# A change to a kernel

A Trainium2 kernel in raw Bass. Each change is traced through the code before it is run; then its result is given, and at the end why.

## The inputs

From the reference program:

~~~python
kernel_name = 'mk_gnn_resnorm_d2_gnn_r8_f81ab7'
~~~

The reference program's inputs, by name, type and shape:

~~~text
x: float32 [6250, 256]
src: int32 [106250]
dst: int32 [106250]
edge_weight: float32 [106250]
edge_weight_n2: float32 [106250]
L0_gnn_batch_ptr: int32 [65]
L0_gnn_W_rel: float32 [256, 256]
L0_gnn_b_rel: float32 [256]
L0_gnn_W_root: float32 [256, 256]
L0_gnn_ln1_w: float32 [256]
L0_gnn_ln1_b: float32 [256]
L0_gnn_W1: float32 [256, 256]
L0_gnn_b1: float32 [256]
L0_gnn_ln2_w: float32 [256]
L0_gnn_ln2_b: float32 [256]
L0_gnn_W2: float32 [256, 256]
L0_gnn_b2: float32 [256]
L1_gnn_gamma: float32 [256]
L1_gnn_beta: float32 [256]
L1_gnn_W_in: float32 [256, 256]
L1_gnn_b_in: float32 [256]
L1_gnn_W_out: float32 [256, 256]
L1_gnn_b_out: float32 [256]
L1_gnn_W_x2i: float32 [512, 512]
L1_gnn_b_x2i: float32 [512]
L1_gnn_W_h2h: float32 [256, 512]
~~~

## The kernel

This version passes the check below. Parts that the changes do not touch are left out, as marked.

~~~python
import concourse.bass as bass
from concourse import mybir
from contextlib import ExitStack
F32 = mybir.dt.float32
I32 = mybir.dt.int32
ALU = mybir.AluOpType
ACT = mybir.ActivationFunctionType
AX = mybir.AxisListType
ENG = mybir.EngineType
N = 6250
E = 106250
D = 256
P = 128
EPS = 1e-5
NB = -(-N // P)
NP = NB * P
LAST = N - (NB - 1) * P
UN = 8
NC = -(-E // (P * 2 * UN)) * 2 * UN
NS = -(-(NC + NB - 1) // (2 * UN)) * 2 * UN
IT = NS // (2 * UN)
TJ = -(-(NS + 12) // P)
TW = TJ * P
F = 3
AW = D + 2
KT = D // P
RING = 4
HOTS = 8
LAG = 6
AHEAD = 12
SG = 4
NR = NS + 16
BW = 56
assert BW >= IT >= NB
def build(nc, a, out):
    ctx = ExitStack()
    with ctx:
        def sb(name, shape, dt=F32):
            return ctx.enter_context(nc.sbuf_tensor(name, shape, dt))
        sems = []
        def sem(name):
            s = ctx.enter_context(nc.semaphore(name))
            sems.append(s)
            return s
        y_dram = nc.dram_tensor("y_nodes", (NP, D), F32, kind="Internal").ap()
        part_dram = nc.dram_tensor("gate_parts", (NP, 2 * D), F32, kind="Internal").ap()
        list_dram = {k: nc.dram_tensor(f"{k}_list", (P * NS, F), I32, kind="Internal").ap() for k in ("dst", "src")}
        steps_dram = {k: nc.dram_tensor(f"{k}_steps", (2 * TJ, P), I32, kind="Internal").ap() for k in ("dst", "src")}
        acc_a = sb("acc_a", [P, NB * AW])
        acc_b = sb("acc_b", [P, NB * AW])
        rec_a = sb("rec_a", [P, NR, F], I32)
        rec_b = sb("rec_b", [P, NR, F], I32)
        gath = sb("gath", [P, 2 * UN * (D + 1)])
        g_row = gath[:, :].rearrange("p (s d) -> p s d", d=D + 1)
# ... lines 55 to 58 left out
        rank_p = ranks[:, 0:NC]
        pos_i = ranks[:, NC:2 * NC].bitcast(I32)
        pos_s = sb("pos_s", [P, 2, UN], I32)
        sc_s = sb("sc_s", [P, 2, UN, F], I32)
        tab = {"dst": sb("tab_dst", [1, 2 * TW], I32),
               "src": sb("tab_src", [1, TW], I32)}
        stp = sb("stp", [P, 16])
        step_n = sb("step_n", [P, TW])
        stp_i = sb("stp_i", [2 * TJ, P], I32)
        node_i = sb("node_i", [P, P], I32)
        node_f = sb("node_f", [P, P])
        blk_i = sb("blk_i", [P, BW], I32)
        blk_f = sb("blk_f", [P, BW])
        blk_n = sb("blk_n", [P, BW])
        t_i = sb("t_i", [P, TJ], I32)
        t_f = sb("t_f", [P, TJ])
        ones = sb("ones", [P, P])
        ident = sb("ident", [P, P])
        ltri = sb("ltri", [P, P])
        cnt = sb("cnt", [P, BW])
        off = {k: sb(f"off_{k}", [P, BW]) for k in ("dst", "src")}
        tw = sb("tw", [P, 12, BW])
        twi = sb("twi", [P, BW], I32)
        ge = sb("ge", [P, TJ, NB - 1])
        bad = sb("bad", [P, 1])
        flag = sb("flag", [P, 1])
        flag_i = sb("flag_i", [P, 1], I32)
        wP, wQ, w2T = (sb(n, [P, KT, D]) for n in ("wP", "wQ", "w2T"))
        b1w, b2w, wh = (sb(n, [P, KT, 2 * D]) for n in ("b1w", "b2w", "wh"))
        rows = sb("rows", [P, 5, D])
        cb = sb("cb", [P, D])
        b1row = acc_a[:, 20 * D:21 * D]
        st_row = sb("st_row", [P, 2, D])
        gb = sb("gb", [P, 2, KT])
        stc = sb("stc", [P, 2, KT])
        bio = sb("bio", [P, 2, KT])
        brl = sb("brl", [P, KT])
        brb = sb("brb", [P, KT, P])
        sel3 = sb("sel3", [P, 5, KT, 3])
        one3 = sb("one3", [1, 3])
        r3 = sb("r3", [3, 2 * D])
# ... lines 100 to 108 left out
        wk = acc_b[:, :]
        src_i = wk[:, 0:NC].bitcast(I32)
        dst_i = wk[:, NC:2 * NC].bitcast(I32)
        dnx_i = wk[:, 2 * NC:3 * NC].bitcast(I32)
        w_f = wk[:, 3 * NC:4 * NC]
        w2_f = wk[:, 4 * NC:5 * NC]
        src_rec = wk[:, 5 * NC:8 * NC].bitcast(I32).rearrange("p (c f) -> p c f", f=F)
        blk = {"dst": wk[:, 8 * NC:9 * NC], "src": wk[:, 9 * NC:10 * NC]}
        mask = wk[:, 10 * NC:11 * NC]
        scan = wk[:, 11 * NC:12 * NC]
        shr = wk[:, 12 * NC:13 * NC].bitcast(I32)
        bx = wk[0:1, 13 * NC:13 * NC + 2 * D]
        raw = acc_a[:, 0:20 * D]
        wrel, wroot, w1T = (raw[:, k * 512:(k + 1) * 512].rearrange("p (t n) -> p t n", t=KT) for k in range(3))
        winT, woutT = (raw[:, (3 + k) * 512:(4 + k) * 512].rearrange("p (t n) -> p t n", t=KT) for k in range(2))
        wx = raw[:, 5 * 512:9 * 512].rearrange("p (t n) -> p t n", t=2 * KT)
# ... lines 125 to 131 left out
        part = gd[:, 8:16, :].rearrange("p (s g) d -> p s (g d)", g=2)
# ... lines 133 to 135 left out
        s2T, oo, fo = (rs[:, 2 * k:2 * k + 2, :] for k in range(3))
        dd = rs[:, 6, :]
        r3T = oneh[0:3, 0:2, :]
        spr = gath[:, 0:TJ * P].rearrange("p (j n) -> p j n", j=TJ)
        spread = [gd[:, q, :].rearrange("p (t n) -> p t n", t=KT) for q in range(2)]
        ps = [ctx.enter_context(nc.psum_tensor(f"ps{k}", [P, 512], F32)) for k in range(8)]
        s_in = sem("edges_loaded")
        s_wt = sem("weights_loaded")
        s_io = sem("iotas_made")
        s_cst = sem("constants_made")
        s_dve = sem("vector_chain")
        s_dead = sem("dead_lists_written")
        s_cnt = sem("counts_ready")
        s_tot = sem("totals_ready")
        s_tr = sem("tables_to_transpose")
        s_trd = sem("tables_transposed")
        s_tbi = sem("tables_in_rows")
        s_tbs = sem("tables_stored")
        s_tbl = sem("tables_loaded")
        s_spr = sem("step_blocks_spread")
        s_sprd = sem("step_blocks_in_psum")
        s_flag = sem("flag_ready")
        s_flt = sem("flag_summed")
        s_pos = {k: sem(f"{k}_positions_ready") for k in ("dst", "src")}
        s_stg = {k: sem(f"{k}_scatter_staged") for k in ("dst", "src")}
        s_sct = {k: [sem(f"{k}_scattered{h}") for h in range(2)] for k in ("dst", "src")}
        s_rel = {k: sem(f"{k}_list_loaded") for k in ("dst", "src")}
        s_fw = sem("fused_weights_in_psum")
        s_fwc = sem("fused_weights_copied")
        s_az = sem("sums_zeroed")
        s_rec = sem("records_staged")
# ... lines 167 to 172 left out
        C_MSG, C_MM, C_ADD = 2 * UN, RING, RING
# ... lines 174 to 197 left out
        def lists():
            return {"dst": (rec_a, 0), "src": (src_rec, 1)}
# ... lines 200 to 216 left out
        def p_load(sp, t):
            sp.dma_start(p_y, y_dram[bass.ds(t * P, P), :]).then_inc(d["p_y_loaded"], 16)
# ... lines 219 to 223 left out
        def f_load(sp, t, q):
            sp.dma_start(yt[:, q, :], y_dram[bass.ds(t * P, P), :]).then_inc(d[f"f_loaded{q}"], 16)
            sp.dma_start(part[:, q, :], part_dram[bass.ds(t * P, P), :]).then_inc(d[f"f_loaded{q}"], 16)
        def out_store(sp, t, h):
            sp.wait_ge(d["f_out"], t + 1)
            sp.dma_start(out[bass.ds(t * P, P), :], fo[:, h, :]).then_inc(d[f"out_stored{h}"], 16)
        @block.sync
        def _(sp):
            for t, v in ((dst_i, a["dst_pc"]), (dnx_i, a["dnx_pc"]), (src_i, a["src_pc"]), (w_f, a["w_pc"]), (w2_f, a["w2_pc"])):
                sp.dma_start(t, v).then_inc(s_in, 16)
            sp.wait_ge(s_io, 2)
            for k in ("dst", "src"):
                sp.dma_start(list_dram[k].rearrange("(p c) f -> p (c f)", p=P),
                             rec_b[:, 0:NS, :].rearrange("p c f -> p (c f)")).then_inc(s_dead, 16)
            for n, k in enumerate(("dst", "src")):
                sp.wait_ge(s_tbi, n + 1)
                sp.dma_start(steps_dram[k], stp_i[:, :]).then_inc(s_tbs, 16)
                sp.wait_ge(s_tbs, 16 * n + 16)
                sp.dma_start(tab[k][:, :], (steps_dram[k] if k == "dst" else steps_dram[k][TJ:2 * TJ, :]).rearrange("a b -> (a b)")[None, :]).then_inc(s_tbl, 16)
            sp.wait_ge(s_flag, 1)
            uns = sp.value_load(flag_i[0:1, 0:1], min_val=0, max_val=1)
            with sp.If(uns > 0):
# ... lines 246 to 286 left out
            def body(i):
                for h in range(2):
                    c = 2 * UN * i + UN * h
                    ge_(pool, s_sct[k][h], 16 * UN * i)
                    nc.gpsimd.tensor_copy(sc_s[:, h, :, :], src[:, bass.ds(c, UN), :]).then_inc(s_stg[k], 1)
                    nc.gpsimd.tensor_copy(pos_s[:, h, :], pos_i[:, bass.ds(c, UN)]).then_inc(s_stg[k], 1)
                    wait_apart(pool, s_stg[k], 4 * i + 2 * h + 2)
                    for j in range(UN):
                        nc.gpsimd.indirect_dma_start(
                            out=list_dram[k], out_offset=bass.IndirectOffsetOnAxis(ap=pos_s[:, h, j:j + 1], axis=0),
                            in_=sc_s[:, h, j, :], in_offset=None).then_inc(s_sct[k][h], 16)
# ... lines 298 to 314 left out
        def _(pool):
# ... lines 316 to 334 left out
            nc.gpsimd.memset(one3[0:1, :], 0.0)
            nc.gpsimd.memset(epsc[:, :], EPS)
            nc.gpsimd.memset(mhalf[:, :], -0.5).then_inc(s_cst, 1)
            pool.wait_ge(s_flag, 1)
            uns = pool.value_load(flag_i[0:1, 0:1], min_val=0, max_val=1)
            with pool.If(uns > 0):
                scatter_pool(pool, "dst")
            gather_pool(pool, a["x"], 0)
            scatter_pool(pool, "src")
            pool.wait_ge(d["y_stored0"], 16 * ((NB + 1) // 2))
            pool.wait_ge(d["y_stored1"], 16 * (NB // 2))
            pool.wait_ge(s_gdt, 1)
# ... lines 347 to 371 left out
        def scale_act(act, phase, first=0, end=IT, extra=None):
            with act.Fori(first, end) as i:
                for s in range(2 * UN):
                    t = 2 * UN * i + s
                    act.wait_ge(s_gat[s], 16 * (IT * phase) + 16 * i + 16)
                    act.wait_ge(s_mm, phase * NS + t + 1)
                    nc.scalar.activation(msg[:, s % RING, 0:D + 1], g_row[:, s, :], ACT.Copy,
                                         scale=rec_s[:, s // UN, s % UN, 2:3].bitcast(F32)).then_inc(s_msg, 1)
                    if extra is not None:
                        extra(i, s)
        @block.scalar
        def _(act):
            raw_loads = [
# ... lines 385 to 391 left out
                (wh[:, :, :], a["W_h2h"].rearrange("(t p) n -> p t n", p=P)),
                (brl[:, :], a["b_rel"]), (bio[:, 0, :], a["b_in"]), (bio[:, 1, :], a["b_out"]),
                (gb[:, 0, :], a["gamma"]), (gb[:, 1, :], a["beta"]), (bx[0:1, :], a["b_x2i"]),
                (b1row, a["b1"].broadcast_to((P, D)))]
            for k, n in enumerate(("ln1_w", "ln1_b", "ln2_w", "ln2_b", "b2")):
                raw_loads.append((rows[:, k, :], a[n].broadcast_to((P, D))))
            for t, v in raw_loads:
                act.dma_start(t, v).then_inc(s_wt, 16)
            scale_act(act, 0)
            def a_tile(t, h):
                act.wait_ge(d["rc_ready"], t + 1)
                act.wait_ge(d["agg_transposed"], t + 1)
                nc.scalar.activation(aggS[:, h, :], acc_a[:, bass.ds(t * AW, D)], ACT.Copy,
                                     scale=rsd[:, h:h + 1]).then_inc(d["agg_scaled"], 1)
                act.wait_ge(d["agg_transposed"], t + 3)
                act.wait_ge(d["z1_ready"], t + 1)
                nc.scalar.copy(aggT[:, h, :], ps[0][:, 0:D]).then_inc(d["aggT_copied"], 1)
                act.wait_ge(d["z1_stats"], t + 1)
                nc.scalar.activation(rsd[:, 2 + h:3 + h], mv[:, h, 1:2], ACT.Sqrt, bias=epsc[:, 0:1]).then_inc(d["z1_std"], 1)
# ... lines 411 to 476 left out
        def steps_pe(pe, phase, first=0, end=IT, extra=None):
            with pe.Fori(first, end) as i:
                for s in range(2 * UN):
                    t = 2 * UN * i + s
                    pe.wait_ge(s_oh, phase * (NS + LAG) + t + 1)
                    pe.wait_ge(s_msg, C_MSG + phase * NS + t + 1)
                    pe.wait_ge(s_add, phase * NS + t + 1)
                    nc.tensor.matmul(ps[s % RING][:, 0:AW], oneh[:, s % HOTS, :], msg[:, s % RING, :],
                                     start=True, stop=True).then_inc(s_mm, 1)
                    if extra is not None:
                        extra(i, s)
        @block.tensor
        def _(pe):
            pe.wait_ge(s_cst, 1)
            def totals(n):
                pe.wait_ge(s_cnt, n + 1)
                nc.tensor.matmul(ps[6][:, 0:BW], ones[:, :], cnt[:, :], start=True, stop=True)
                nc.tensor.matmul(ps[6][:, 64:64 + BW], ltri[:, :], cnt[:, :], start=True, stop=True).then_inc(s_tot, 1)
                if n == 0:
                    pe.wait_ge(s_flt, 1)
                    nc.tensor.matmul(ps[6][:, 128:129], ones[:, :], bad[:, :], start=True, stop=True).then_inc(s_tot, 1)
                pe.wait_ge(s_tr, n + 1)
                nc.tensor.transpose(ps[7][0:2 * TJ, 0:P], stp[:, 0:2 * TJ], ident[:, :]).then_inc(s_trd, 1)
                if n == 0:
                    pe.wait_ge(s_spr, 1)
                    for j in range(TJ):
                        last = nc.tensor.matmul(ps[j // 4][:, j % 4 * P:(j % 4 + 1) * P], spr[:, j, :], ident[:, :], start=True, stop=True)
                    last.then_inc(s_sprd, 1)
            totals(0)
            pe.wait_ge(s_wt, 16 * 20)
            pe.wait_ge(s_fwc, 1)
            for lhs, k0 in ((wrel, 0), (wroot, 1)):
                for m in range(KT):
                    for k in range(KT):
                        last = nc.tensor.matmul(ps[k0][:, m * D:(m + 1) * D], lhs[:, k, m * P:(m + 1) * P], w1T[:, k, :],
                                                start=(k == 0), stop=(k == KT - 1))
                last.then_inc(s_fw, 1)
            for k in range(KT):
                last = nc.tensor.matmul(ps[2][:, 0:D], brb[:, k, :], w1T[:, k, :], start=(k == 0), stop=(k == KT - 1))
            last.then_inc(s_fw, 1)
            n = 1
            for q, lhs in enumerate((winT, woutT)):
                for m in range(KT):
                    bank = 3 + (2 * q + m) % 2
                    if 2 * q + m >= 2:
                        pe.wait_ge(s_fwc, 4 + 2 * q + m - 1)
                    for k in range(KT):
                        last = nc.tensor.matmul(ps[bank][:, :], lhs[:, k, m * P:(m + 1) * P], wx[:, q * KT + k, :],
                                                start=(k == 0), stop=(k == KT - 1))
                    last.then_inc(s_fw, 1)
            for q in range(2):
                for k in range(KT):
                    nc.tensor.matmul(ps[5][0:3, :], sel3[:, q, k, :], wx[:, q * KT + k, :], start=(q == 0 and k == 0), stop=False)
            nc.tensor.matmul(ps[5][0:3, :], one3[0:1, :], bx[0:1, :], start=False, stop=True).then_inc(s_fw, 1)
            totals(1)
            pe.wait_ge(s_az, 1)
            steps_pe(pe, 0)
            def a_tile(t, h):
                pe.wait_ge(d["agg_scaled"], t + 1)
                pe.wait_ge(d["aggT_copied"], t + 1)
                for k in range(KT):
                    last = nc.tensor.transpose(ps[0][:, k * P:(k + 1) * P], aggS[:, h, k * P:(k + 1) * P], ident[:, :])
                last.then_inc(d["agg_transposed"], 1)
                pe.wait_ge(d[f"xs_loaded{h}"], 16 * t + (16 if h else 32))
                pe.wait_ge(d["aggT_copied"], t + 2)
                pe.wait_ge(d["z1_stats"], t)
                for k in range(KT):
                    nc.tensor.matmul(ps[1][:, 0:D], xT[:, h, k * P:(k + 1) * P], wQ[:, k, :], start=(k == 0), stop=False)
                for k in range(KT):
                    last = nc.tensor.matmul(ps[1][:, 0:D], aggT[:, h, k * P:(k + 1) * P], wP[:, k, :], start=False, stop=(k == KT - 1))
                last.then_inc(d["z1_ready"], 1)
# ... lines 548 to 631 left out
        def _(dve):
            v = nc.vector
            chain = [0, 0]
            def link(ins, apart=False):
                chain[0] += 1
                ins.then_inc(s_dve, 1)
                if apart:
                    wait_apart(dve, s_dve, chain[1] + chain[0])
                else:
                    dve.wait_ge(s_dve, chain[1] + chain[0])
# ... lines 642 to 644 left out
                def start(self, i):
                    self.at = chain[0]
                    chain[1] = i * self.per
                def end(self):
                    assert chain[0] - self.at == self.per, (chain[0] - self.at)
                    chain[0] = self.at + self.n * self.per
                    chain[1] = 0
            for s, c in ((s_msg, C_MSG), (s_mm, C_MM), (s_add, C_ADD), (d["agg_transposed"], 2),
# ... lines 653 to 655 left out
                dve.sem_inc(s, c)
            dve.wait_ge(s_cst, 1)
            v.tensor_copy(node_f[:, :], node_i[:, :])
            v.tensor_copy(blk_f[:, :], blk_i[:, :])
            v.tensor_copy(t_f[:, :], t_i[:, :])
            v.memset(cnt[:, :], 0.0)
            v.memset(off["dst"][:, :], 0.0)
            v.memset(off["src"][:, :], 0.0)
            v.memset(stp[:, :], 0.0)
            v.memset(tw[:, :, :], 0.0)
            v.memset(rank_p, 0.0)
            link(v.memset(one3[0:1, 2:3], 1.0))
            link(v.tensor_scalar(blk_n[:, :], blk_f[:, :], float(P), None, ALU.mult))
            dve.wait_ge(s_in, 80)
            def records(k, key_i, row_i, wt):
                r = lists()[k][0]
                link(v.tensor_copy(r[:, 0:NC, 0], row_i))
                if k == "dst":
                    link(v.tensor_copy(r[:, 0:NC, 1].bitcast(F32), key_i))
                else:
                    link(v.tensor_single_scalar(shr, key_i, P - 1, ALU.bitwise_and))
                    link(v.tensor_copy(r[:, 0:NC, 1].bitcast(F32), shr))
                link(v.tensor_copy(r[:, 0:NC, 2].bitcast(F32), wt))
                link(v.tensor_single_scalar(shr, key_i, 7, ALU.arith_shift_right))
                link(v.tensor_copy(blk[k], shr))
            def counts(k):
                lp = looped(NB, 1)
                with dve.Fori(0, NB) as b:
                    lp.start(b)
                    link(v.tensor_scalar(mask, blk[k], blk_f[:, bass.ds(b, 1)], None, ALU.is_equal, ALU.add,
                                         accum_out=cnt[:, bass.ds(b, 1)]))
                    lp.end()
            def shifted(o, x):
                link(v.tensor_copy(twi[:, :], x))
                link(v.tensor_single_scalar(twi[:, :], twi[:, :], 7, ALU.arith_shift_right))
                link(v.tensor_copy(o, twi[:, :]))
            def step_tables(k, n):
                T = lambda q: tw[:, q, :]
# ... lines 694 to 726 left out
                    link(v.tensor_scalar(stp[:, 0:TJ], stp[:, 0:TJ], tmp[:, 0:1], None, ALU.min))
                dve.sem_inc(s_tr, 1)
                dve.wait_ge(s_trd, n + 1)
                if n:
                    dve.wait_ge(s_tbs, 16 * n)
                v.tensor_copy(stp_i[:, :], ps[7][0:2 * TJ, 0:P]).then_inc(s_tbi, 1)
                if n == 0:
                    for j in range(TJ):
                        ins = v.tensor_scalar(spr[:, j, :], ones[:, :], stp[:, TJ + j:TJ + j + 1], None, ALU.mult)
                    ins.then_inc(s_spr, 1)
                    dve.wait_ge(s_sprd, 1)
                    link(v.memset(g_row[:, :, D:D + 1], 1.0))
                    link(v.tensor_scalar(step_n[:, 0:4 * P], ps[0][:, :], float(P), None, ALU.mult))
                    link(v.tensor_scalar(step_n[:, 4 * P:TW], ps[1][:, 0:TW - 4 * P], float(P), None, ALU.mult))
            def rank_block(k, b):
                link(v.tensor_scalar(mask, blk[k], blk_f[:, bass.ds(b, 1)], None, ALU.is_equal))
                link(v.tensor_tensor_scan(scan, mask, mask, off[k][:, bass.ds(b, 1)], ALU.add, ALU.max), True)
                link(v.copy_predicated(rank_p, mask.bitcast(I32), scan))
            def positions(k):
                link(v.tensor_scalar(scan, rank_p, 1.0, None, ALU.subtract))
                link(v.tensor_copy(shr, scan))
                mi = mask.bitcast(I32)
                link(v.tensor_single_scalar(mi, shr, P - 1, ALU.bitwise_and))
                link(v.tensor_single_scalar(shr, shr, 7, ALU.arith_shift_right))
                link(v.scalar_tensor_tensor(pos_i, mi, float(NS), shr, ALU.mult, ALU.add))
                dve.sem_inc(s_pos[k], 1)
            records("dst", dst_i, src_i, w_f)
            link(v.tensor_tensor(mask, dst_i, dnx_i, ALU.is_gt))
            link(v.tensor_reduce(bad[:, :], mask, AX.X, ALU.max))
            dve.sem_inc(s_flt, 1)
            counts("dst")
            dve.sem_inc(s_cnt, 1)
            dve.wait_ge(s_tot, 2)
            link(v.tensor_scalar(flag[:, :], ps[6][:, 128:129], 1.0, None, ALU.min))
            v.tensor_copy(flag_i[:, :], flag[:, :]).then_inc(s_flag, 1)
            step_tables("dst", 0)
            records("src", src_i, dst_i, w2_f)
            dve.wait_ge(s_wt, 16 * 20)
            for k in range(KT):
                v.tensor_scalar(brb[:, k, :], ones[:, :], brl[:, k:k + 1], None, ALU.mult)
            v.tensor_copy(sel3[:, 0, :, 0], bio[:, 0, :])
            v.tensor_copy(sel3[:, 1, :, 1], bio[:, 1, :]).then_inc(s_fwc, 1)
            dve.wait_ge(s_fw, 1)
            v.tensor_copy(wP[:, :, :].rearrange("p t n -> p (t n)"), ps[0][:, :]).then_inc(s_fwc, 1)
            dve.wait_ge(s_fw, 2)
            v.tensor_copy(wQ[:, :, :].rearrange("p t n -> p (t n)"), ps[1][:, :]).then_inc(s_fwc, 1)
            dve.wait_ge(s_fw, 3)
            v.tensor_tensor(cb[:, :], ps[2][:, 0:D], b1row, ALU.add).then_inc(s_fwc, 1)
            for n in range(4):
                dve.wait_ge(s_fw, 4 + n)
                v.tensor_copy((b1w, b2w)[n // 2][:, n % 2, :], ps[3 + n % 2][:, :]).then_inc(s_fwc, 1)
            dve.wait_ge(s_fw, 8)
            link(v.tensor_copy(r3[:, :], ps[5][0:3, :]))
            v.memset(acc_a[:, :], 0.0).then_inc(s_az, 1)
            counts("src")
            dve.sem_inc(s_cnt, 1)
            dve.wait_ge(s_tot, 3)
            step_tables("src", 1)
            dve.wait_ge(s_flag, 1)
            uns = dve.value_load(flag_i[0:1, 0:1], min_val=0, max_val=1)
            keep = chain[0]
# ... lines 788 to 796 left out
            with dve.If(uns < 1):
                dve.sem_inc(s_dve, used)
            dve.wait_ge(s_dve, chain[0])
            def load_table(k, at, top):
                return nc.values_load_multi_w_load_instructions(
                    tab[k][0:1, bass.ds(at, UN)], engines=[ENG.DVE], min_val=0, max_val=top,
                    skip_runtime_bounds_check_because="the chip clamps chunks to the list, and counts blocks up to the last")[1]
            def sum_steps(k, acc, phase, ranges, extra=None, per=0):
                staged = (0, NS + AHEAD, NS + AHEAD + NS // SG + 3)[phase]
                dve.wait_ge(s_tbl, 32)
                if phase:
                    dve.wait_ge(s_rec, staged)
                    dve.wait_ge(s_oh, phase * (NS + LAG))
                    dve.wait_ge(s_mm, phase * NS + RING)
                def stage_one(chunk, slot):
                    v.tensor_copy(rec_s[:, slot // UN, slot % UN, :],
                                  rec_a[:, bass.ds(chunk, 1), :].rearrange("p o f -> p (o f)")).then_inc(s_rec, 1)
# ... lines 814 to 816 left out
                def hot(t, slot):
                    node = rec_s[:, slot // UN, slot % UN, 1:2].bitcast(F32)
                    o = oneh[:, slot % HOTS, :]
                    if k == "dst":
                        v.tensor_scalar(o, node_f[:, :], step_n[:, bass.ds(t, 1)], node, ALU.add, ALU.is_equal).then_inc(s_oh, 1)
                    else:
                        v.tensor_scalar(o, node_f[:, :], node, None, ALU.is_equal).then_inc(s_oh, 1)
                if phase == 0:
                    dve.wait_ge(s_dead, 32)
                    for g in range(-(-AHEAD // UN)):
                        chunks = load_table(k, UN * g, NS - 1)
                        for j in range(min(UN, AHEAD - UN * g)):
                            stage_one(chunks[j], UN * g + j)
                else:
# ... lines 831 to 835 left out
                def body(i):
                    for h in range(2):
                        g = 2 * i + h
                        if phase == 0:
                            chunks = load_table(k, UN * g + AHEAD, NS - 1)
                        blocks = load_table(k, (TW if k == "dst" else 0) + UN * g, NB - 1)
                        for j in range(UN):
                            t = UN * g + j
                            s = UN * h + j
# ... lines 845 to 857 left out
                            elif (s + LAG) % SG == 0:
                                stage_some(t + LAG + SG, (s + LAG + SG) % (2 * UN))
                            dve.wait_ge(s_add, phase * NS + t + RING)
                            dve.wait_ge(s_mm, phase * NS + t + RING + 1)
                            o = acc[:, bass.ds(blocks[j] * AW, AW)]
                            v.tensor_tensor(o, o, ps[s % RING][:, 0:AW], ALU.add).then_inc(s_add, 1)
                for first, end, ex in ranges:
                    lp = looped(end - first, per if ex else 0)
                    with dve.Fori(first, end) as i:
                        lp.start(i - first if first else i)
                        body(i)
                        if ex:
                            extra(i)
                        lp.end()
            sum_steps("dst", acc_a, 0, ((0, IT, True),), extra=lambda i: rank_block("src", i), per=3)
            positions("src")
            def norm(o, z, q, w, b, rs):
                link(v.reciprocal(rsd[:, rs:rs + 1], rsd[:, rs:rs + 1]))
                link(v.scalar_tensor_tensor(z, z, mv[:, q, 0:1], w, ALU.subtract, ALU.mult))
                return v.scalar_tensor_tensor(o, z, rsd[:, rs:rs + 1], b, ALU.mult, ALU.add)
# ... lines 878 to 881 left out
            def a_tile(t, h):
                count_tile(t, h)
                dve.wait_ge(d["z1_ready"], t + 3)
                link(v.tensor_tensor(zs1, ps[1][:, 0:D], cb[:, :], ALU.add))
                link(v.bn_stats(st6[:, h, :], zs1), True)
                v.bn_aggr(mv[:, h, :], st6[:, h, :]).then_inc(d["z1_stats"], 1)
                dve.wait_ge(d["z1_std"], t + 1)
                ge_(dve, d["r1_transposed"], t - 1)
                norm(u1[:, h, :], zs1, h, rows[:, 0, :], rows[:, 1, :], 2 + h).then_inc(d["z1_norm"], 1)
# ... lines 891 to 910 left out
            PER = 2 * (1 + 2 + 2 + 2 + 3 + 1 + 1 + 1)
# ... lines 912 to 952 left out
            dve.wait_ge(d["y_stored1"], 16 * (NB // 2))
            link(v.memset(g_row[:, :, D:D + 1], 1.0))
            dve.sem_inc(s_gdt, 1)
            sum_steps("dst", acc_a, 1, ((0, IT, False),))
            dve.wait_ge(s_rel["src"], 16)
            sum_steps("src", acc_b, 2, ((0, IT, False),))
            dve.wait_ge(s_add, C_ADD + 3 * NS)
            for q, acc in enumerate((acc_a, acc_b)):
                link(v.tensor_copy(rs3[:, :, q:q + 1], acc[:, :].rearrange("p (b c) -> p b c", c=AW)[:, :, D:D + 1]))
# ... lines 962 to 1006 left out
def kernel(**inputs):
# ... lines 1008 to 1017 left out
    def column(v):
        return np.ascontiguousarray(v.reshape(-1, P).T)
    def row(v):
        return np.ascontiguousarray(v[None, :])
# ... lines 1022 to 1036 left out
    ins = {k: nc.dram_tensor(k, v.shape, mybir.dt.from_np(v.dtype), kind="ExternalInput").ap() for k, v in arrays.items()}
    out = nc.dram_tensor("out", (N, D), F32, kind="ExternalOutput").ap()
# ... lines 1039 to 1042 left out
~~~

## The check

Each version is built for the chip and then run in the instruction-level simulator with its race detector on. The run must end, and the outputs must be finite and agree with the reference within bounds. A version can fail by a data race, a semaphore race, a deadlock, NaN or inf, wrong values, a read of memory that it has not written, or a refusal by the build. The simulator fills memory that was never written with NaN and refuses most reads of bytes that still belong to an earlier tile. The race detector takes semaphore waits and drains, with what follows from them, as order. Queue order serves between TensorE's matmuls and transposes, except in the row-tile case below; on another engine it does not order a compute instruction's write after an earlier compute instruction's read, whatever the distance. It also counts as data races, when nothing orders them, two engines on one PSUM bank and 32-partition quadrant, reads included; two matmuls from different row tiles of one tiling mode into one bank and quadrant; and two Pool instructions in which different Q7 cores both read or both write the same 16 partitions, the cores being counted from each operand's start partition. A wait on an engine's compute instruction covers its earlier compute instructions. Most reads of SBUF or PSUM bytes last written under another tensor's name are refused, padding included.

## Change 1, to the kernel above

~~~diff
--- before.py
+++ after.py
@@ -3,6 +3,7 @@
 from contextlib import ExitStack
 F32 = mybir.dt.float32
 I32 = mybir.dt.int32
+BF16 = mybir.dt.bfloat16
 ALU = mybir.AluOpType
 ACT = mybir.ActivationFunctionType
 AX = mybir.AxisListType
@@ -45,7 +46,6 @@
         y_dram = nc.dram_tensor("y_nodes", (NP, D), F32, kind="Internal").ap()
         part_dram = nc.dram_tensor("gate_parts", (NP, 2 * D), F32, kind="Internal").ap()
         list_dram = {k: nc.dram_tensor(f"{k}_list", (P * NS, F), I32, kind="Internal").ap() for k in ("dst", "src")}
-        steps_dram = {k: nc.dram_tensor(f"{k}_steps", (2 * TJ, P), I32, kind="Internal").ap() for k in ("dst", "src")}
         acc_a = sb("acc_a", [P, NB * AW])
         acc_b = sb("acc_b", [P, NB * AW])
         rec_a = sb("rec_a", [P, NR, F], I32)
@@ -60,22 +60,23 @@
         pos_i = ranks[:, NC:2 * NC].bitcast(I32)
         pos_s = sb("pos_s", [P, 2, UN], I32)
         sc_s = sb("sc_s", [P, 2, UN, F], I32)
-        tab = {"dst": sb("tab_dst", [1, 2 * TW], I32),
-               "src": sb("tab_src", [1, TW], I32)}
+        tab_b = {k: sb(f"tab_{k}", [1, TW], I32) for k in ("dst", "src")}
+        tab_c = sb("tab_c", [1, TW], I32)
         stp = sb("stp", [P, 16])
         step_n = sb("step_n", [P, TW])
-        stp_i = sb("stp_i", [2 * TJ, P], I32)
         node_i = sb("node_i", [P, P], I32)
         node_f = sb("node_f", [P, P])
         blk_i = sb("blk_i", [P, BW], I32)
         blk_f = sb("blk_f", [P, BW])
-        blk_n = sb("blk_n", [P, BW])
         t_i = sb("t_i", [P, TJ], I32)
         t_f = sb("t_f", [P, TJ])
         ones = sb("ones", [P, P])
         ident = sb("ident", [P, P])
         ltri = sb("ltri", [P, P])
         cnt = sb("cnt", [P, BW])
+        sgn = sb("sgn", [P, BW])
+        half_b = sb("half_b", [P, BW])
+        one_b = sb("one_b", [P, BW])
         off = {k: sb(f"off_{k}", [P, BW]) for k in ("dst", "src")}
         tw = sb("tw", [P, 12, BW])
         twi = sb("twi", [P, BW], I32)
@@ -87,7 +88,6 @@
         b1w, b2w, wh = (sb(n, [P, KT, 2 * D]) for n in ("b1w", "b2w", "wh"))
         rows = sb("rows", [P, 5, D])
         cb = sb("cb", [P, D])
-        b1row = acc_a[:, 20 * D:21 * D]
         st_row = sb("st_row", [P, 2, D])
         gb = sb("gb", [P, 2, KT])
         stc = sb("stc", [P, 2, KT])
@@ -113,11 +113,14 @@
         w_f = wk[:, 3 * NC:4 * NC]
         w2_f = wk[:, 4 * NC:5 * NC]
         src_rec = wk[:, 5 * NC:8 * NC].bitcast(I32).rearrange("p (c f) -> p c f", f=F)
-        blk = {"dst": wk[:, 8 * NC:9 * NC], "src": wk[:, 9 * NC:10 * NC]}
+        blk = {"dst": wk[:, 8 * NC:8 * NC + NC // 2].bitcast(BF16), "src": wk[:, 9 * NC:9 * NC + NC // 2].bitcast(BF16)}
+        sign_o = wk[:, 9 * NC + NC // 2:10 * NC].bitcast(BF16)
+        hits = wk[:, 8 * NC + NC // 2:9 * NC].bitcast(BF16)
         mask = wk[:, 10 * NC:11 * NC]
         scan = wk[:, 11 * NC:12 * NC]
         shr = wk[:, 12 * NC:13 * NC].bitcast(I32)
         bx = wk[0:1, 13 * NC:13 * NC + 2 * D]
+        b1r = wk[0:1, 13 * NC + 2 * D:13 * NC + 3 * D]
         raw = acc_a[:, 0:20 * D]
         wrel, wroot, w1T = (raw[:, k * 512:(k + 1) * 512].rearrange("p (t n) -> p t n", t=KT) for k in range(3))
         winT, woutT = (raw[:, (3 + k) * 512:(4 + k) * 512].rearrange("p (t n) -> p t n", t=KT) for k in range(2))
@@ -136,30 +139,30 @@
         s2T, oo, fo = (rs[:, 2 * k:2 * k + 2, :] for k in range(3))
         dd = rs[:, 6, :]
         r3T = oneh[0:3, 0:2, :]
-        spr = gath[:, 0:TJ * P].rearrange("p (j n) -> p j n", j=TJ)
         spread = [gd[:, q, :].rearrange("p (t n) -> p t n", t=KT) for q in range(2)]
         ps = [ctx.enter_context(nc.psum_tensor(f"ps{k}", [P, 512], F32)) for k in range(8)]
-        s_in = sem("edges_loaded")
+        s_in = {n: sem(f"{n}_loaded") for n in ("dst", "dst_next", "src", "w", "w2")}
         s_wt = sem("weights_loaded")
         s_io = sem("iotas_made")
         s_cst = sem("constants_made")
         s_dve = sem("vector_chain")
         s_dead = sem("dead_lists_written")
         s_cnt = sem("counts_ready")
+        s_blk = sem("blocks_by_source_ready")
+        s_sgn = sem("signs_summed")
+        s_mska = sem("mask_half_made")
+        s_msk = sem("mask_made")
+        s_rnk = sem("block_ranked")
         s_tot = sem("totals_ready")
-        s_tr = sem("tables_to_transpose")
-        s_trd = sem("tables_transposed")
-        s_tbi = sem("tables_in_rows")
-        s_tbs = sem("tables_stored")
-        s_tbl = sem("tables_loaded")
-        s_spr = sem("step_blocks_spread")
-        s_sprd = sem("step_blocks_in_psum")
+        s_tr = sem("tables_made")
+        s_trd = sem("tables_in_rows")
         s_flag = sem("flag_ready")
         s_flt = sem("flag_summed")
         s_pos = {k: sem(f"{k}_positions_ready") for k in ("dst", "src")}
         s_stg = {k: sem(f"{k}_scatter_staged") for k in ("dst", "src")}
         s_sct = {k: [sem(f"{k}_scattered{h}") for h in range(2)] for k in ("dst", "src")}
         s_rel = {k: sem(f"{k}_list_loaded") for k in ("dst", "src")}
+        s_one = sem("selector_made")
         s_fw = sem("fused_weights_in_psum")
         s_fwc = sem("fused_weights_copied")
         s_az = sem("sums_zeroed")
@@ -229,17 +232,13 @@
             sp.dma_start(out[bass.ds(t * P, P), :], fo[:, h, :]).then_inc(d[f"out_stored{h}"], 16)
         @block.sync
         def _(sp):
-            for t, v in ((dst_i, a["dst_pc"]), (dnx_i, a["dnx_pc"]), (src_i, a["src_pc"]), (w_f, a["w_pc"]), (w2_f, a["w2_pc"])):
-                sp.dma_start(t, v).then_inc(s_in, 16)
+            for n, t, v in (("dst", dst_i, a["dst_pc"]), ("dst_next", dnx_i, a["dnx_pc"]), ("src", src_i, a["src_pc"]),
+                            ("w", w_f, a["w_pc"]), ("w2", w2_f, a["w2_pc"])):
+                sp.dma_start(t, v).then_inc(s_in[n], 16)
             sp.wait_ge(s_io, 2)
             for k in ("dst", "src"):
                 sp.dma_start(list_dram[k].rearrange("(p c) f -> p (c f)", p=P),
                              rec_b[:, 0:NS, :].rearrange("p c f -> p (c f)")).then_inc(s_dead, 16)
-            for n, k in enumerate(("dst", "src")):
-                sp.wait_ge(s_tbi, n + 1)
-                sp.dma_start(steps_dram[k], stp_i[:, :]).then_inc(s_tbs, 16)
-                sp.wait_ge(s_tbs, 16 * n + 16)
-                sp.dma_start(tab[k][:, :], (steps_dram[k] if k == "dst" else steps_dram[k][TJ:2 * TJ, :]).rearrange("a b -> (a b)")[None, :]).then_inc(s_tbl, 16)
             sp.wait_ge(s_flag, 1)
             uns = sp.value_load(flag_i[0:1, 0:1], min_val=0, max_val=1)
             with sp.If(uns > 0):
@@ -335,6 +334,9 @@
             nc.gpsimd.memset(one3[0:1, :], 0.0)
             nc.gpsimd.memset(epsc[:, :], EPS)
             nc.gpsimd.memset(mhalf[:, :], -0.5).then_inc(s_cst, 1)
+            nc.gpsimd.memset(acc_a[:, 20 * D:], 0.0).then_inc(s_az, 1)
+            pool.wait_ge(s_fw, 4 + 2 * KT)
+            nc.gpsimd.memset(acc_a[:, 0:20 * D], 0.0).then_inc(s_az, 1)
             pool.wait_ge(s_flag, 1)
             uns = pool.value_load(flag_i[0:1, 0:1], min_val=0, max_val=1)
             with pool.If(uns > 0):
@@ -392,11 +394,32 @@
                 (wh[:, :, :], a["W_h2h"].rearrange("(t p) n -> p t n", p=P)),
                 (brl[:, :], a["b_rel"]), (bio[:, 0, :], a["b_in"]), (bio[:, 1, :], a["b_out"]),
                 (gb[:, 0, :], a["gamma"]), (gb[:, 1, :], a["beta"]), (bx[0:1, :], a["b_x2i"]),
-                (b1row, a["b1"].broadcast_to((P, D)))]
+                (b1r, a["b1"])]
             for k, n in enumerate(("ln1_w", "ln1_b", "ln2_w", "ln2_b", "b2")):
                 raw_loads.append((rows[:, k, :], a[n].broadcast_to((P, D))))
             for t, v in raw_loads:
                 act.dma_start(t, v).then_inc(s_wt, 16)
+            def signs(first, end):
+                with act.Fori(first, end) as b:
+                    nc.scalar.activation(sign_o, blk["src"], ACT.Sign, bias=half_b[:, bass.ds(b, 1)],
+                                         accum_out=sgn[:, bass.ds(b, 1)]).then_inc(s_sgn, 1)
+                    act.wait_ge(s_sgn, b + 1)
+            act.wait_ge(s_blk, 1)
+            signs(0, 9)
+            act.wait_ge(s_cst, 1)
+            act.wait_ge(s_one, 1)
+            act.wait_ge(s_wt, 16 * 20)
+            nc.scalar.copy(sel3[:, 0, :, 0], bio[:, 0, :])
+            nc.scalar.copy(sel3[:, 1, :, 1], bio[:, 1, :])
+            for k in range(KT):
+                ins = nc.scalar.activation(brb[:, k, :], ones[:, :], ACT.Copy, scale=brl[:, k:k + 1])
+            ins.then_inc(s_fwc, 1)
+            fused = [wP[:, :, :].rearrange("p t n -> p (t n)"), wQ[:, :, :].rearrange("p t n -> p (t n)"), cb[:, :],
+                     b1w[:, 0, :], b1w[:, 1, :], b2w[:, 0, :], b2w[:, 1, :], r3[:, :]]
+            for n, o in enumerate(fused):
+                act.wait_ge(s_fw, n + 1)
+                nc.scalar.copy(o, ps[4 + n % 2][0:o.shape[0], 0:o.shape[1]]).then_inc(s_fwc, 1)
+            signs(9, NB)
             scale_act(act, 0)
             def a_tile(t, h):
                 act.wait_ge(d["rc_ready"], t + 1)
@@ -496,41 +519,41 @@
                     pe.wait_ge(s_flt, 1)
                     nc.tensor.matmul(ps[6][:, 128:129], ones[:, :], bad[:, :], start=True, stop=True).then_inc(s_tot, 1)
                 pe.wait_ge(s_tr, n + 1)
-                nc.tensor.transpose(ps[7][0:2 * TJ, 0:P], stp[:, 0:2 * TJ], ident[:, :]).then_inc(s_trd, 1)
-                if n == 0:
-                    pe.wait_ge(s_spr, 1)
-                    for j in range(TJ):
-                        last = nc.tensor.matmul(ps[j // 4][:, j % 4 * P:(j % 4 + 1) * P], spr[:, j, :], ident[:, :], start=True, stop=True)
-                    last.then_inc(s_sprd, 1)
-            totals(0)
+                for j in range(TJ):
+                    last = nc.tensor.matmul(ps[6 + j // 4][:, j % 4 * P:(j % 4 + 1) * P],
+                                            stp[:, TJ + j:TJ + j + 1].broadcast_to((P, P)), ident[:, :], start=True, stop=True)
+                for j in range(TJ if n == 0 else 0):
+                    last = nc.tensor.matmul(ps[2 + j // 4][0:1, j % 4 * P:(j % 4 + 1) * P], stp[:, j:j + 1], ident[:, :],
+                                            start=True, stop=True)
+                last.then_inc(s_trd, 1)
             pe.wait_ge(s_wt, 16 * 20)
             pe.wait_ge(s_fwc, 1)
-            for lhs, k0 in ((wrel, 0), (wroot, 1)):
+            for q, lhs in enumerate((wrel, wroot)):
                 for m in range(KT):
                     for k in range(KT):
-                        last = nc.tensor.matmul(ps[k0][:, m * D:(m + 1) * D], lhs[:, k, m * P:(m + 1) * P], w1T[:, k, :],
+                        last = nc.tensor.matmul(ps[4 + q][:, m * D:(m + 1) * D], lhs[:, k, m * P:(m + 1) * P], w1T[:, k, :],
                                                 start=(k == 0), stop=(k == KT - 1))
                 last.then_inc(s_fw, 1)
+            pe.wait_ge(s_fwc, 2)
             for k in range(KT):
-                last = nc.tensor.matmul(ps[2][:, 0:D], brb[:, k, :], w1T[:, k, :], start=(k == 0), stop=(k == KT - 1))
-            last.then_inc(s_fw, 1)
-            n = 1
-            for q, lhs in enumerate((winT, woutT)):
-                for m in range(KT):
-                    bank = 3 + (2 * q + m) % 2
-                    if 2 * q + m >= 2:
-                        pe.wait_ge(s_fwc, 4 + 2 * q + m - 1)
-                    for k in range(KT):
-                        last = nc.tensor.matmul(ps[bank][:, :], lhs[:, k, m * P:(m + 1) * P], wx[:, q * KT + k, :],
-                                                start=(k == 0), stop=(k == KT - 1))
-                    last.then_inc(s_fw, 1)
+                nc.tensor.matmul(ps[4][:, 0:D], brb[:, k, :], w1T[:, k, :], start=(k == 0), stop=False)
+            nc.tensor.matmul(ps[4][:, 0:D], ones[0:1, :], b1r, start=False, stop=True).then_inc(s_fw, 1)
+            for n in range(2 * KT):
+                q, m = n // KT, n % KT
+                pe.wait_ge(s_fwc, 3 + n)
+                for k in range(KT):
+                    last = nc.tensor.matmul(ps[4 + (n + 1) % 2][:, :], (winT, woutT)[q][:, k, m * P:(m + 1) * P], wx[:, q * KT + k, :],
+                                            start=(k == 0), stop=(k == KT - 1))
+                last.then_inc(s_fw, 1)
+            pe.wait_ge(s_fwc, 3 + 2 * KT)
             for q in range(2):
                 for k in range(KT):
-                    nc.tensor.matmul(ps[5][0:3, :], sel3[:, q, k, :], wx[:, q * KT + k, :], start=(q == 0 and k == 0), stop=False)
-            nc.tensor.matmul(ps[5][0:3, :], one3[0:1, :], bx[0:1, :], start=False, stop=True).then_inc(s_fw, 1)
+                    nc.tensor.matmul(ps[4 + (2 * KT + 1) % 2][0:3, :], sel3[:, q, k, :], wx[:, q * KT + k, :], start=(q == 0 and k == 0), stop=False)
+            nc.tensor.matmul(ps[4 + (2 * KT + 1) % 2][0:3, :], one3[0:1, :], bx[0:1, :], start=False, stop=True).then_inc(s_fw, 1)
+            totals(0)
+            steps_pe(pe, 0, 0, 1)
             totals(1)
-            pe.wait_ge(s_az, 1)
-            steps_pe(pe, 0)
+            steps_pe(pe, 0, 1, IT)
             def a_tile(t, h):
                 pe.wait_ge(d["agg_scaled"], t + 1)
                 pe.wait_ge(d["aggT_copied"], t + 1)
@@ -659,14 +682,15 @@
             v.tensor_copy(blk_f[:, :], blk_i[:, :])
             v.tensor_copy(t_f[:, :], t_i[:, :])
             v.memset(cnt[:, :], 0.0)
+            v.memset(sgn[:, :], 0.0)
             v.memset(off["dst"][:, :], 0.0)
             v.memset(off["src"][:, :], 0.0)
             v.memset(stp[:, :], 0.0)
             v.memset(tw[:, :, :], 0.0)
-            v.memset(rank_p, 0.0)
-            link(v.memset(one3[0:1, 2:3], 1.0))
-            link(v.tensor_scalar(blk_n[:, :], blk_f[:, :], float(P), None, ALU.mult))
-            dve.wait_ge(s_in, 80)
+            link(v.memset(rank_p, 0.0))
+            v.memset(one3[0:1, 2:3], 1.0).then_inc(s_one, 1)
+            link(v.tensor_scalar(half_b[:, :], blk_f[:, :], -1.0, 0.5, ALU.mult, ALU.add))
+            link(v.tensor_scalar(one_b[:, :], blk_f[:, :], -1.0, None, ALU.mult))
             def records(k, key_i, row_i, wt):
                 r = lists()[k][0]
                 link(v.tensor_copy(r[:, 0:NC, 0], row_i))
@@ -676,15 +700,13 @@
                     link(v.tensor_single_scalar(shr, key_i, P - 1, ALU.bitwise_and))
                     link(v.tensor_copy(r[:, 0:NC, 1].bitcast(F32), shr))
                 link(v.tensor_copy(r[:, 0:NC, 2].bitcast(F32), wt))
+            def counts(k, first, n):
+                for u in range(n):
+                    link(v.tensor_scalar(hits, blk[k], blk_f[:, bass.ds(first + u, 1)], None, ALU.is_equal, ALU.add,
+                                         accum_out=cnt[:, bass.ds(first + u, 1)]))
+            def blocks_of(k, key_i):
                 link(v.tensor_single_scalar(shr, key_i, 7, ALU.arith_shift_right))
                 link(v.tensor_copy(blk[k], shr))
-            def counts(k):
-                lp = looped(NB, 1)
-                with dve.Fori(0, NB) as b:
-                    lp.start(b)
-                    link(v.tensor_scalar(mask, blk[k], blk_f[:, bass.ds(b, 1)], None, ALU.is_equal, ALU.add,
-                                         accum_out=cnt[:, bass.ds(b, 1)]))
-                    lp.end()
             def shifted(o, x):
                 link(v.tensor_copy(twi[:, :], x))
                 link(v.tensor_single_scalar(twi[:, :], twi[:, :], 7, ALU.arith_shift_right))
@@ -727,17 +749,16 @@
                     link(v.tensor_scalar(stp[:, 0:TJ], stp[:, 0:TJ], tmp[:, 0:1], None, ALU.min))
                 dve.sem_inc(s_tr, 1)
                 dve.wait_ge(s_trd, n + 1)
-                if n:
-                    dve.wait_ge(s_tbs, 16 * n)
-                v.tensor_copy(stp_i[:, :], ps[7][0:2 * TJ, 0:P]).then_inc(s_tbi, 1)
-                if n == 0:
-                    for j in range(TJ):
-                        ins = v.tensor_scalar(spr[:, j, :], ones[:, :], stp[:, TJ + j:TJ + j + 1], None, ALU.mult)
-                    ins.then_inc(s_spr, 1)
-                    dve.wait_ge(s_sprd, 1)
-                    link(v.memset(g_row[:, :, D:D + 1], 1.0))
-                    link(v.tensor_scalar(step_n[:, 0:4 * P], ps[0][:, :], float(P), None, ALU.mult))
-                    link(v.tensor_scalar(step_n[:, 4 * P:TW], ps[1][:, 0:TW - 4 * P], float(P), None, ALU.mult))
+                half, rest = slice(0, 4 * P), slice(4 * P, TW)
+                for part, bank in ((half, ps[6]), (rest, ps[7])):
+                    src = bank[:, 0:part.stop - part.start]
+                    if k == "dst":
+                        v.tensor_scalar(step_n[:, part], src, float(P), None, ALU.mult)
+                    v.tensor_copy(tab_b[k][:, part], src[0:1, :])
+                if k == "dst":
+                    for part, bank in ((half, ps[2]), (rest, ps[3])):
+                        v.tensor_copy(tab_c[:, part], bank[0:1, 0:part.stop - part.start])
+                link(v.memset(bad[:, :], 0.0))
             def rank_block(k, b):
                 link(v.tensor_scalar(mask, blk[k], blk_f[:, bass.ds(b, 1)], None, ALU.is_equal))
                 link(v.tensor_tensor_scan(scan, mask, mask, off[k][:, bass.ds(b, 1)], ALU.add, ALU.max), True)
@@ -750,38 +771,29 @@
                 link(v.tensor_single_scalar(shr, shr, 7, ALU.arith_shift_right))
                 link(v.scalar_tensor_tensor(pos_i, mi, float(NS), shr, ALU.mult, ALU.add))
                 dve.sem_inc(s_pos[k], 1)
-            records("dst", dst_i, src_i, w_f)
+            dve.wait_ge(s_in["dst"], 16)
+            blocks_of("dst", dst_i)
+            dve.wait_ge(s_in["src"], 16)
+            blocks_of("src", src_i)
+            dve.sem_inc(s_blk, 1)
+            CU = 7
+            lp = looped(NB // CU, CU)
+            with dve.Fori(0, NB // CU) as r:
+                lp.start(r)
+                counts("dst", r * CU, CU)
+                lp.end()
+            dve.sem_inc(s_cnt, 1)
+            dve.wait_ge(s_in["dst_next"], 16)
             link(v.tensor_tensor(mask, dst_i, dnx_i, ALU.is_gt))
             link(v.tensor_reduce(bad[:, :], mask, AX.X, ALU.max))
             dve.sem_inc(s_flt, 1)
-            counts("dst")
-            dve.sem_inc(s_cnt, 1)
             dve.wait_ge(s_tot, 2)
             link(v.tensor_scalar(flag[:, :], ps[6][:, 128:129], 1.0, None, ALU.min))
             v.tensor_copy(flag_i[:, :], flag[:, :]).then_inc(s_flag, 1)
             step_tables("dst", 0)
-            records("src", src_i, dst_i, w2_f)
-            dve.wait_ge(s_wt, 16 * 20)
-            for k in range(KT):
-                v.tensor_scalar(brb[:, k, :], ones[:, :], brl[:, k:k + 1], None, ALU.mult)
-            v.tensor_copy(sel3[:, 0, :, 0], bio[:, 0, :])
-            v.tensor_copy(sel3[:, 1, :, 1], bio[:, 1, :]).then_inc(s_fwc, 1)
-            dve.wait_ge(s_fw, 1)
-            v.tensor_copy(wP[:, :, :].rearrange("p t n -> p (t n)"), ps[0][:, :]).then_inc(s_fwc, 1)
-            dve.wait_ge(s_fw, 2)
-            v.tensor_copy(wQ[:, :, :].rearrange("p t n -> p (t n)"), ps[1][:, :]).then_inc(s_fwc, 1)
-            dve.wait_ge(s_fw, 3)
-            v.tensor_tensor(cb[:, :], ps[2][:, 0:D], b1row, ALU.add).then_inc(s_fwc, 1)
-            for n in range(4):
-                dve.wait_ge(s_fw, 4 + n)
-                v.tensor_copy((b1w, b2w)[n // 2][:, n % 2, :], ps[3 + n % 2][:, :]).then_inc(s_fwc, 1)
-            dve.wait_ge(s_fw, 8)
-            link(v.tensor_copy(r3[:, :], ps[5][0:3, :]))
-            v.memset(acc_a[:, :], 0.0).then_inc(s_az, 1)
-            counts("src")
-            dve.sem_inc(s_cnt, 1)
-            dve.wait_ge(s_tot, 3)
-            step_tables("src", 1)
+            dve.wait_ge(s_in["w"], 16)
+            records("dst", dst_i, src_i, w_f)
+            link(v.memset(g_row[:, :, D:D + 1], 1.0))
             dve.wait_ge(s_flag, 1)
             uns = dve.value_load(flag_i[0:1, 0:1], min_val=0, max_val=1)
             keep = chain[0]
@@ -797,13 +809,12 @@
             with dve.If(uns < 1):
                 dve.sem_inc(s_dve, used)
             dve.wait_ge(s_dve, chain[0])
-            def load_table(k, at, top):
+            def load_table(tab, at, top):
                 return nc.values_load_multi_w_load_instructions(
-                    tab[k][0:1, bass.ds(at, UN)], engines=[ENG.DVE], min_val=0, max_val=top,
+                    tab[0:1, bass.ds(at, UN)], engines=[ENG.DVE], min_val=0, max_val=top,
                     skip_runtime_bounds_check_because="the chip clamps chunks to the list, and counts blocks up to the last")[1]
-            def sum_steps(k, acc, phase, ranges, extra=None, per=0):
+            def sum_steps(k, acc, phase, ranges):
                 staged = (0, NS + AHEAD, NS + AHEAD + NS // SG + 3)[phase]
-                dve.wait_ge(s_tbl, 32)
                 if phase:
                     dve.wait_ge(s_rec, staged)
                     dve.wait_ge(s_oh, phase * (NS + LAG))
@@ -824,7 +835,7 @@
                 if phase == 0:
                     dve.wait_ge(s_dead, 32)
                     for g in range(-(-AHEAD // UN)):
-                        chunks = load_table(k, UN * g, NS - 1)
+                        chunks = load_table(tab_c, UN * g, NS - 1)
                         for j in range(min(UN, AHEAD - UN * g)):
                             stage_one(chunks[j], UN * g + j)
                 else:
@@ -837,8 +848,8 @@
                     for h in range(2):
                         g = 2 * i + h
                         if phase == 0:
-                            chunks = load_table(k, UN * g + AHEAD, NS - 1)
-                        blocks = load_table(k, (TW if k == "dst" else 0) + UN * g, NB - 1)
+                            chunks = load_table(tab_c, UN * g + AHEAD, NS - 1)
+                        blocks = load_table(tab_b[k], UN * g, NB - 1)
                         for j in range(UN):
                             t = UN * g + j
                             s = UN * h + j
@@ -861,15 +872,31 @@
                             dve.wait_ge(s_mm, phase * NS + t + RING + 1)
                             o = acc[:, bass.ds(blocks[j] * AW, AW)]
                             v.tensor_tensor(o, o, ps[s % RING][:, 0:AW], ALU.add).then_inc(s_add, 1)
-                for first, end, ex in ranges:
-                    lp = looped(end - first, per if ex else 0)
+                for first, end, extra, per, after in ranges:
+                    lp = looped(end - first, per)
                     with dve.Fori(first, end) as i:
                         lp.start(i - first if first else i)
                         body(i)
-                        if ex:
+                        if extra is not None:
                             extra(i)
                         lp.end()
-            sum_steps("dst", acc_a, 0, ((0, IT, True),), extra=lambda i: rank_block("src", i), per=3)
+                    if after is not None:
+                        after()
+            def src_tables():
+                dve.wait_ge(s_sgn, NB)
+                link(v.tensor_scalar(sgn[:, 0:NB], sgn[:, 0:NB], float(NC), 0.5, ALU.add, ALU.mult))
+                link(v.tensor_tensor(cnt[:, 0:NB], sgn[:, 0:NB], sgn[:, 1:NB + 1], ALU.subtract))
+                dve.sem_inc(s_cnt, 1)
+                dve.wait_ge(s_tot, 3)
+                step_tables("src", 1)
+            def src_records():
+                dve.wait_ge(s_in["w2"], 16)
+                records("src", src_i, dst_i, w2_f)
+            dve.wait_ge(s_az, 2)
+            sum_steps("dst", acc_a, 0, (
+                (0, 1, None, 0, src_tables),
+                (1, NB + 1, lambda i: rank_block("src", i - 1), 3, src_records),
+                (NB + 1, IT, None, 0, None)))
             positions("src")
             def norm(o, z, q, w, b, rs):
                 link(v.reciprocal(rsd[:, rs:rs + 1], rsd[:, rs:rs + 1]))
@@ -953,9 +980,9 @@
             dve.wait_ge(d["y_stored1"], 16 * (NB // 2))
             link(v.memset(g_row[:, :, D:D + 1], 1.0))
             dve.sem_inc(s_gdt, 1)
-            sum_steps("dst", acc_a, 1, ((0, IT, False),))
+            sum_steps("dst", acc_a, 1, ((0, IT, None, 0, None),))
             dve.wait_ge(s_rel["src"], 16)
-            sum_steps("src", acc_b, 2, ((0, IT, False),))
+            sum_steps("src", acc_b, 2, ((0, IT, None, 0, None),))
             dve.wait_ge(s_add, C_ADD + 3 * NS)
             for q, acc in enumerate((acc_a, acc_b)):
                 link(v.tensor_copy(rs3[:, :, q:q + 1], acc[:, :].rearrange("p (b c) -> p b c", c=AW)[:, :, D:D + 1]))
~~~

### Trace

1. Diff, in order.
 - Names: BF16 added. `steps_dram`, `stp_i`, `blk_n`, `b1row` and `spr` go.
 - Buffers: `tab` becomes `tab_b` and `tab_c`. `sgn`, `half_b`, `one_b` are new.
 - acc_b views: `blk` becomes bf16. `sign_o`, `hits`, `b1r` are new.
 - Semaphores: `s_in` splits in five. `s_blk`, `s_sgn`, `s_one` and three unused ones appear; the table store, load and spread ones go.
 - SP: the table round trip goes. Pool: two memsets of `acc_a`, `s_az` to 2.
 - ACT: signs, `sel3`, `brb`, eight evacuations of ps[4] and ps[5].
 - PE: fused weights first, then `totals(0)`, one trip, `totals(1)`, the rest. Tables come by matmul into ps[6], ps[7], ps[2], ps[3].
 - DVE: block keys first, counts in sevens, src tables after trip 0, src records after the ranks.

2. Constants. NB = 49, NC = 832, NS = 880, IT = 55, TJ = 7, TW = 896, BW = 56, AW = 258. `NB // CU` = 7 and 7*7 = 49, so every dst block is counted. `acc_b` holds 12642 columns; `b1r` ends at 13*832 + 768 = 11584. 416 fp32 columns give 832 bf16, so `blk`, `hits` and `sign_o` fit and are disjoint. SBUF changes by -512 - 224 + 672 = -64 bytes; the table tensors stay at 3*TW.

3. Input waits. `blocks_of("dst")` follows `s_in["dst"]`, `blocks_of("src")` follows `s_in["src"]`. The comparison with `dnx_i` follows `s_in["dst_next"]`. `records("dst")` needs src, dst and w, all waited; `src_records` adds w2. Each semaphore carries one DMA of 16, so partial completions cannot mix.

4. Counts loop. `looped(7, 7)` sets `chain[1]` = 7r. Trip 0 waits on base+1..7, trip 3 on base+22..28, trip 6 on base+43..49. The `hits` rewrites are each linked. Block numbers to 48 are exact in bf16, and `accum_out` is the fp32 `cnt`.

5. Signs. The bias is 0.5 - b, so sign(block + 0.5 - b) is +1 for block >= b, else -1, never 0. The sum is 2*ge - 832; (sum + 832)*0.5 = ge. `cnt[b]` = ge[b] - ge[b+1]; for b = 48 column 49 is read. Is it written? `v.memset(sgn[:, :], 0.0)` zeroes it and the transform covers 0:49 only, so block 48 gets ge[48]. A padding key above block 48 would be miscounted, but the key preparation is left out; NS is sized for NC + NB - 1 chunks, in keeping with all keys lying in 49 blocks.

6. Sign ordering. b = 0 waits for 1, b = 8 for 9, then `signs(9, NB)` waits for 10 up to 49. That orders the rewrites of `sign_o`. `half_b`, `blk["src"]` and the zeros precede `dve.sem_inc(s_blk, 1)` through links. DVE touches `sgn` again only after `s_sgn` = 49.

7. Fused-weight banks. `s_fwc` = 1 after `brb`. PE writes ps[4] and ps[5], `s_fw` = 1, 2. Evacuation n reads bank 4 + n%2 and brings `s_fwc` to n+2.
 - cb into ps[4] waits for 2: evacuation 0 of ps[4] is done.
 - n = 0 into ps[5] waits for 3; n = 1 into ps[4] for 4; n = 2 into ps[5] for 5; n = 3 into ps[4] for 6.
 - r3 into ps[5] waits for 7: evacuation 5 of ps[5] is done.
 No bank is written while ACT reads it. The final `s_fw` is 8 = 4 + 2*KT, the value Pool waits for.

8. Operands there. cb becomes brb*w1T plus `ones[0:1, :]` times `b1r`, K = 1 at partition 0 on both sides, which adds b1 on all 128 rows. `one3` column 2 is set by DVE with `s_one`; ACT waits for it before incrementing `s_fwc`, so PE is covered. `ones` comes under `s_cst`; `sel3`'s Pool memset is in left-out lines.

9. Does anything read b2w or r3 before evacuations 6 and 7, which PE never waits for directly? PE's later `s_msg` waits are on ACT activations issued after them, and a wait on an engine's compute instruction covers its earlier compute instructions. DVE's read of `cb` follows PE's `z1_ready`.

10. DVE lost `wait_ge(s_wt, 16 * 20)`. `rows` and similar are read by DVE later. PE waits for 320 before the fused weights, and `totals(0)` now follows them; DVE waits for `s_tot` 2, so the loads are ordered transitively.

11. acc_a. The first memset covers columns 5120 on, where `b1row` no longer lives. The second covers the weights after `s_fw` = 8, when PE has finished all reads. DVE adds only after `dve.wait_ge(s_az, 2)`.

12. Table matmuls. lhsT[k, m] = stp[k, 7+j] for all m, rhs is the identity, so out[m, n] = stp[n, 7+j] on every row, as `step_n` needs. j = 0..3 fill ps[6], j = 4..6 fill ps[7][0:384]; `rest` is 896 - 512 = 384. Chunk rows land on partition 0 of ps[2] and ps[3]. Every group is a single matmul, so clearing bits harms no sum: the Trainium skill's PSUM page says `first_mm` clears bits over the bank, not data. The stationary operand's zero step is in the free dimension, its partitions stepping by one row.

13. ps[6] is shared by totals and tables. DVE's flag read and linked table work precede `sem_inc(s_tr, 1)`; the middle of `step_tables` is left out. PE writes after that wait, DVE reads after `s_trd`. `link(v.memset(bad[:, :], 0.0))` then waits, covering the preceding copies, so register loads from the tables and PE's next writes are ordered. PE's first step into ps[2] needs `s_oh`, issued later. `bad` was read by PE before `s_tot` 2.

14. Possible cycle at the split loop? Trip 0 covers t = 0..15 on both PE and DVE. PE needs `s_oh`, `s_msg`, `s_add` for those only. ACT finishes `signs(9, NB)` before scaling and needs no DVE tables there. DVE then reaches `s_sgn` 49, increments `s_cnt` to 2, PE runs `totals(1)`, `s_tot` = 3, `s_tr` = 2, `s_trd` = 2. PE resumes at trip 1. Pool's wait for `s_fw` 8 depends on ACT, PE, `s_blk` and `s_one`, none of which need Pool beyond `s_cst`, already given.

15. Ranks. Range (1, 50) calls `rank_block("src", i - 1)` for 0..48; `lp.start(i - first)` gives chain offsets 0, 3, ..., 144. `off["src"]` is ready from trip 0's tables. The new `src_records` uses linked `shr` and `src_rec`, before `positions` raises `s_pos["src"]`. The single-trip range has per = 0 and no links.

16. g_row's ones column is set before any `stage_one`; `spr` no longer overlaps `gath`. The path to ACT is DVE, `s_rec`, gather, `s_gat`, with the gather side partly left out.

17. Weighing. No printed line yields a fault. The riskiest new accesses are the PE table writes to ps[6], closed by `pe.wait_ge(s_tr, n + 1)` and the linked memset of `bad`, and ACT's drain of ps[4]/ps[5], closed by `pe.wait_ge(s_fwc, 3 + n)`. Residual doubt lies in builder acceptance of the broadcast stationary operand and in the unseen padding keys. The forecast is a pass.

Verdict before the run: it passes the check (chance of passing: 80 in 100).

### Result

The version passed the check.

## Why change 1 passed

A near version failed with a data race:

~~~text
RaceCondition: Single-core race (core 0)
READ(blk_f) without proper synchronization with prior op WRITE(blk_f) which is DVE instruction #2, but this READ is only synchronized with DVE instructions through #0.
Prior Instruction I-2846 : DVE TensorCopy out=[dt.float32@blk_f_set:[[56, 128], [1, 56]]] in=[dt.int32@blk_i_set:[[56, 128], [1, 56]]] 
[cut]
~~~

From that version to this one (the hunks that bear on the fault; 18 others are left out):

~~~diff
--- before.py
+++ after.py
@@ -679,11 +683,13 @@
             v.tensor_copy(t_f[:, :], t_i[:, :])
             v.memset(cnt[:, :], 0.0)
+            v.memset(sgn[:, :], 0.0)
             v.memset(off["dst"][:, :], 0.0)
             v.memset(off["src"][:, :], 0.0)
             v.memset(stp[:, :], 0.0)
             v.memset(tw[:, :, :], 0.0)
-            v.memset(rank_p, 0.0)
+            link(v.memset(rank_p, 0.0))
             v.memset(one3[0:1, 2:3], 1.0).then_inc(s_one, 1)
-            link(v.tensor_scalar(blk_n[:, :], blk_f[:, :], float(P), None, ALU.mult))
+            link(v.tensor_scalar(half_b[:, :], blk_f[:, :], -1.0, 0.5, ALU.mult, ALU.add))
+            link(v.tensor_scalar(one_b[:, :], blk_f[:, :], -1.0, None, ALU.mult))
             def records(k, key_i, row_i, wt):
                 r = lists()[k][0]
~~~

The place most easily broken is the DVE setup. `v.tensor_copy(blk_f[:, :], blk_i[:, :])` writes `blk_f`, and `half_b` and `one_b` are computed from it a few instructions later. The old kernel waited in between through `link(v.memset(one3[0:1, 2:3], 1.0))`. The change needs that memset's increment for `s_one`, so that wait disappears.

In the near version `v.memset(rank_p, 0.0)` was unlinked and the `one3` memset raised only `s_one`. The next line, `link(v.tensor_scalar(blk_n[:, :], blk_f[:, :], ...))`, had no DVE wait before it. The message fits: the write is DVE #2, the read is synchronized only through #0. The reader is cut off, but it is likely this `blk_n` operation, since its own `link` protects later readers.

The passing version has `link(v.memset(rank_p, 0.0))`. Its wait on `s_dve` covers the earlier DVE instructions, the `blk_f` copy among them, before `half_b` reads. The deciding rule is the check's: semaphore waits and drains give order, and a wait on an engine's compute instruction covers its earlier compute instructions. The Trainium skill's VectorE page likewise says that the DRAIN does not make a same-engine read-after-write safe, though it measured that one intervening DVE operation removed the stale read. The near version was not run on a chip.

The trace in hindsight. The forecast was right, but no step examined the wait that decided the near version. Step 6 followed `half_b` to ACT "through links" without asking what orders DVE's own read of `blk_f` before it; step 17 named ps[6] and the ps[4]/ps[5] drains as riskiest. Steps 3, 7, 13 and 14 close other real risks, and their counts hold: `s_fwc` waits of 3 to 7, `s_fw` 8. Steps 5, 8, 13 and 16 rested partly on left-out lines. The result settles that the build accepts the broadcast stationary operand, and that padding keys spoil nothing for these inputs.

To carry over. When a linked DVE instruction has its increment moved to another semaphore, look for the next DVE read of anything written before it, and check that some wait on the DVE chain still stands between them.
